# A change to a kernel

A Trainium2 kernel in Tile. Each change is traced through the code before it is run; then its result is given, and at the end why.

## The inputs

From the reference program:

~~~python
kernel_name = 'mk_seq_preln_d1_jaxref_r4_85541d'
_drawn_inputs = setup_inputs
def setup_inputs(seed: int=0):
    np.random.seed(seed)
    _w = jnp.asarray
    def _L0_attn_setup():
        import jax, jax.numpy as jnp
        import numpy as np
        B, T, D, H = (64, 128, 256, 256)
        key = jax.random.key(seed)
        k1, k2, k3 = jax.random.split(key, 3)
        scale = 0.02
        return {'x': jax.random.normal(k1, (B, T, D), dtype=jnp.float32), 'Wi': jax.random.normal(k2, (H, D), dtype=jnp.float32) * scale, 'bi': jnp.zeros((H,), dtype=jnp.float32), 'Wh': jax.random.normal(k3, (H, H), dtype=jnp.float32) * scale, 'bh': jnp.zeros((H,), dtype=jnp.float32)}
    _L0_attn_in = _L0_attn_setup()
    def _L0_ffn_setup():
        import jax, jax.numpy as jnp
        import numpy as np
        B, T, D = (4, 512, 256)
        H, DH, E, SEL = (8, 64, 5, 2)
        def _topk_mask(logits, k):
            _, idx = jax.lax.top_k(logits, k)
            return jnp.sum(jax.nn.one_hot(idx, logits.shape[-1], dtype=logits.dtype), axis=-2)
        key = jax.random.key(seed)
        ks = jax.random.split(key, 7)
        s = 0.02
        x = jax.random.normal(ks[0], (B, T, D), dtype=jnp.float32)
        Wq = jax.random.normal(ks[1], (D, H * DH), dtype=jnp.float32) * s
        Wk = jax.random.normal(ks[2], (D, H * DH), dtype=jnp.float32) * s
        Ws = jax.random.normal(ks[3], (D, H * E), dtype=jnp.float32) * s
        Wd = jax.random.normal(ks[4], (D, H * E), dtype=jnp.float32) * s
        Wv = jax.random.normal(ks[5], (E, D, DH), dtype=jnp.float32) * s
        Wo = jax.random.normal(ks[6], (E, DH, D), dtype=jnp.float32) * s
        return {'x': x, 'Wq': Wq, 'Wk': Wk, 'Ws': Ws, 'Wd': Wd, 'Wv': Wv, 'Wo': Wo}
    _L0_ffn_in = _L0_ffn_setup()
    _d = {'L0_attn_x': _L0_attn_in['x'], 'L0_attn_Wi': _L0_attn_in['Wi'], 'L0_attn_bi': _L0_attn_in['bi'], 'L0_attn_Wh': _L0_attn_in['Wh'], 'L0_attn_bh': _L0_attn_in['bh'], 'L0_ffn_Wq': _L0_ffn_in['Wq'], 'L0_ffn_Wk': _L0_ffn_in['Wk'], 'L0_ffn_Ws': _L0_ffn_in['Ws'], 'L0_ffn_Wd': _L0_ffn_in['Wd'], 'L0_ffn_Wv': _L0_ffn_in['Wv'], 'L0_ffn_Wo': _L0_ffn_in['Wo']}
    _x0 = _d['L0_attn_x']
    _d['L0_attn_x'] = jax.random.normal(jax.random.fold_in(jax.random.key(seed), 1), (2, 2048, 256), dtype=_x0.dtype)
    del _x0
    return _d
def setup_inputs(seed=0):
    import zlib
    import numpy as np
    out = dict(_drawn_inputs(seed))
    spreads = {'L0_attn_bi': (0.0, 0.1), 'L0_attn_bh': (0.0, 0.1)}
    factors = {'L0_ffn_Wq': 8.0,
     'L0_ffn_Wk': 8.0,
     'L0_ffn_Ws': 7.448,
     'L0_ffn_Wd': 5.795,
     'L0_ffn_Wv': 2.752,
     'L0_ffn_Wo': 2.773}
    for name, (base, spread) in spreads.items():
        noise = np.random.default_rng([zlib.crc32(name.encode()), seed]).standard_normal(out[name].shape)
        drawn = base * np.exp(spread * noise) if base else spread * noise
        out[name] = jnp.asarray(drawn.astype(out[name].dtype))
    for name, factor in factors.items():
        out[name] = (out[name] * factor).astype(out[name].dtype)
    return out
~~~

## The kernel

This version passes the check below. Parts that the changes do not touch are left out, as marked.

~~~python
from contextlib import ExitStack
import concourse.bass as bass
import concourse.tile as tile
from concourse import mybir
from concourse.masks import make_identity
from concourse._compat import with_exitstack
F32 = mybir.dt.float32
I32 = mybir.dt.int32
AF = mybir.ActivationFunctionType
ALU = mybir.AluOpType
AX = mybir.AxisListType
P = 128
EPS = 1e-5
PSUM = bass.MemoryType.PSUM
# ... lines 15 to 30 left out
):
    nc = tc.nc
    B, T, D = x.shape
    E, _, DH = Wv.shape
    H = Wq.shape[1] // DH
    KC = D // P
    NCH = T // P
    NP = H // 2
    QB = 512
    NQ = T // QB
    QS = QB // P
    ED = E * DH
    HE = H * E
    SCALE = float(DH) ** -0.5
    const = ctx.enter_context(tc.tile_pool(name="const", bufs=1))
    keep = ctx.enter_context(tc.tile_pool(name="keep", bufs=1))
    rw = ctx.enter_context(ExitStack())
    rconst = rw.enter_context(tc.tile_pool(name="rconst", bufs=1))
    xt = []
    for c in range(NCH):
        t = rconst.tile([P, B, D], F32, tag=f"x{c}", name=f"x{c}")
        xt.append(t)
    dram = ctx.enter_context(tc.tile_pool(name="dram", bufs=1, space=bass.MemoryType.DRAM))
    x1d = dram.tile([NCH, P, B, D], F32, name="x1d")
    xvd = dram.tile([B, NCH // 4, P, 4, DH, E], F32, name="xvd")
    def load_x(c):
        nc.sync.dma_start(
            out=xt[c], in_=x.rearrange("b (n s) d -> s n b d", s=NCH)[c]
        )
    load_x(0)
    wi = rconst.tile([P, KC, D], F32, name="wi")
    wh = rconst.tile([P, KC, D], F32, name="wh")
    bias = rconst.tile([P, 2, KC], F32, name="bias")
# ... lines 64 to 66 left out
    with nc.allow_non_contiguous_dma(reason="two columns of biases"):
        nc.scalar.dma_start(out=bias[:, 0, :], in_=bi.rearrange("(c p) -> p c", p=P))
        nc.scalar.dma_start(out=bias[:, 1, :], in_=bh.rearrange("(c p) -> p c", p=P))
    nc.vector.tensor_tensor(bsum, bias[:, 0, :], bias[:, 1, :], ALU.add)
    ident = const.tile([P, P], F32, name="ident")
    make_identity(nc, ident)
    for c in range(1, NCH):
        load_x(c)
    wsd = const.tile([P, KC, 2 * HE], F32, name="wsd")
    nc.scalar.dma_start(out=wsd[:, :, 0:HE], in_=Ws.rearrange("(c p) g -> p c g", p=P))
    nc.scalar.dma_start(out=wsd[:, :, HE:], in_=Wd.rearrange("(c p) g -> p c g", p=P))
    wq = const.tile([P, KC, H * DH], F32, name="wq")
    wk = const.tile([P, KC, H * DH], F32, name="wk")
    wv = const.tile([P, KC, E, DH], F32, name="wv")
    wo = const.tile([P, (ED + P - 1) // P, D], F32, name="wo")
    nc.sync.dma_start(out=wq, in_=Wq.rearrange("(c p) h -> p c h", p=P))
    nc.sync.dma_start(out=wk, in_=Wk.rearrange("(c p) h -> p c h", p=P))
    for kc in range(KC):
        nc.sync.dma_start(
            out=wv[:, kc], in_=Wv[:, kc * P : (kc + 1) * P, :].rearrange("e p k -> p e k")
        )
    wo_rows = Wo.rearrange("e k d -> (e k) d")
    o_chunks = [(i, min(P, ED - i)) for i in range(0, ED, P)]
    for i, (r0, n) in enumerate(o_chunks):
        nc.sync.dma_start(out=wo[0:n, i, :], in_=wo_rows[r0 : r0 + n, :])
    fold = const.tile([P, DH], F32, name="fold")
    nc.vector.tensor_tensor(fold, ident[:, 0:DH], ident[:, DH:P], ALU.add)
    ones32 = const.tile([P, 32], F32, name="ones32")
    nc.vector.memset(ones32, 1.0)
# ... lines 96 to 138 stand in the diff
    xi = rst.tile([P, KC, S, B, NS], F32, name="xi")
    hs = rst.tile([P, KC, S, B, NS], F32, name="hs")
    ends = rst.tile([P, KC, B, NS + 1], F32, name="ends")
# ... lines 142 to 155 stand in the diff
                    nc.tensor.transpose(
                        tp[:, kc, b, :], xn[:, b, kc * P : (kc + 1) * P], ident
# ... lines 158 to 163 stand in the diff
                    nc.tensor.matmul(
                        px.rearrange("p b n -> p (b n)"),
                        lhsT=wi[:, kc, mc * P : (mc + 1) * P],
                        rhs=xnT[:, kc].rearrange("p b n -> p (b n)"),
                        start=kc == 0,
                        stop=kc == KC - 1,
                    )
# ... lines 171 to 176 stand in the diff
    ) as ps_h, tc.tile_pool(name="ps_c", bufs=1, space=PSUM) as ps_c:
        def run(nm, from_zero, keep_states):
            prev = None if from_zero else (lambda kc, b: ends[:, kc, b, 0:NS])
            for s in range(S):
                dst = {}
                if keep_states:
                    h = hs[:, :, s]
                elif s == S - 1:
                    h = ends[:, :, :, 1:]
                else:
                    h = sp.tile([P, KC, B, NS], F32, tag="h", name=f"h{nm}_{s}")
                for b in range(B):
                    if prev is None:
                        for mc in range(KC):
                            nc.scalar.activation(h[:, mc, b, :], xi[:, mc, s, b, :], AF.Tanh)
                        continue
                    ph = [
                        ps_h.tile([P, NS], F32, tag=f"ph{b}_{mc}", name=f"ph{nm}_{s}_{b}_{mc}")
                        for mc in range(KC)
                    ]
                    pre = sp.tile([P, KC, NS], F32, tag=f"pre{b}", name=f"pre{nm}_{s}_{b}")
                    for mc in range(KC):
# ... lines 199 to 206 left out
                        nc.vector.tensor_tensor(
                            pre[:, mc, :], ph[mc], xi[:, mc, s, b, :], ALU.add
# ... lines 209 to 212 left out
        run("b", False, True)
        N = KC * B * NS
        off = sp.tile([P, KC, B, NS], F32, tag="off", bufs=1, name="off")
        nc.vector.tensor_tensor(off, hs[:, :, S - 1], ends[:, :, :, 1:], ALU.subtract)
        good = sp.tile([P, KC, B, NS], F32, tag="good", bufs=1, name="good")
        nc.vector.tensor_scalar(good, off, TOL, None, ALU.is_le)
        nc.vector.scalar_tensor_tensor(good, off, -TOL, good, ALU.is_ge, ALU.mult)
        count = sp.tile([P, 1], F32, tag="count", bufs=1, name="count")
        nc.vector.tensor_reduce(count, good.rearrange("p c b n -> p (c b n)"), AX.X, ALU.add)
        pc = ps_c.tile([1, 1], F32, tag="pc", name="pc")
        nc.tensor.matmul(pc, lhsT=count, rhs=ones, start=True, stop=True)
        again = sp.tile([1, 1], I32, tag="again", bufs=1, name="again")
        nc.vector.tensor_scalar(again, pc, float(P * N) - 0.5, None, ALU.is_lt)
        flag = nc.values_load(again[0:1, 0:1], min_val=0, max_val=1)
        with tc.If(flag > 0):
# ... lines 228 to 317 stand in the diff
    ps_s = att.enter_context(tc.tile_pool(name="ps_s", bufs=2, space=PSUM))
    ps_o = att.enter_context(tc.tile_pool(name="ps_o", bufs=2, space=PSUM))
    ps_m = att.enter_context(tc.tile_pool(name="ps_m", bufs=2, space=PSUM))
    def misc(shape, nm):
        return ps_m.tile(shape, F32, tag="m", name=nm)
    heads = [(b, h) for b in range(B) for h in range(H)]
    units = [(i, n) for i in range(len(heads)) for n in range(NQ)]
    NT = len(units) * U_T
    k_of, v_of, q_of, xq_of, y_of = {}, {}, {}, {}, {}
    ring, part_of, low_of, o_of, es_of = {}, {}, {}, {}, {}
    HC = NCH // 2
    R = 32
    def keys(i, part):
        b, h = heads[i]
        if part == 0:
# ... lines 333 to 339 stand in the diff
                nc.tensor.matmul(
                    pk[g * R : (g + 1) * R],
                    lhsT=wk[:, kc, d0 : d0 + R],
                    rhs=xc[:, kc, c0 // 2 : (c0 + HC) // 2, o, :],
                    start=kc == 0,
                    stop=kc == KC - 1,
                    tile_position=(0, g * R),
                )
        nc.scalar.copy(k_of[i][:, c0 // 2 : (c0 + HC) // 2, :], pk)
    def queries(i, part):
        b, h = heads[i]
        pq = misc([P, QB], f"pq{i}_{part}")
        for kc in range(KC):
            for g in range(4):
                n, d0 = 2 * part + g // 2, h * DH + g % 2 * R
# ... lines 355 to 361 stand in the diff
                )
        q = ap.tile([P, QB], F32, tag="q", name=f"q{i}_{part}")
        qs = ap.tile([P, QB], F32, tag="qs", name=f"qs{i}_{part}")
        nc.scalar.mul(q, pq, -SCALE)
        nc.sync.dma_start(out=qs[0:DH, :], in_=q[DH:P, :])
        nc.sync.dma_start(out=qs[DH:P, :], in_=q[0:DH, :])
        q_of[i, 2 * part] = (q, qs)
        q_of[i, 2 * part + 1] = (qs, q)
    def experts(b, c):
        if c % 4 == 0:
            xq_of["x", b] = ap.tile([P, 4, DH, E], F32, tag="xw", bufs=1, name=f"xw{b}_{c}")
        pv = misc([P, E, DH], f"pv{b}_{c}")
# ... lines 374 to 380 stand in the diff
            )
        nc.scalar.copy(xq_of["x", b][:, c % 4], pv.rearrange("p e k -> p k e"))
        if c % 4 == 3:
            nc.sync.dma_start(out=xvd[b, c // 4], in_=xq_of["x", b])
    def fetch(i, part):
        xq = ap.tile([P, 4, DH, E], F32, tag="xq", bufs=1, name=f"xq{i}_{part}")
        nc.sync.dma_start(out=xq, in_=xvd[heads[i][0], part])
        xq_of[i, part] = xq
    def mix(i, part):
# ... lines 390 to 398 stand in the diff
    def mix_sum(i, part):
        pr = xq_of.pop(("p", i, part))
        nc.vector.tensor_reduce(v_of[i][:, 4 * part : 4 * part + 4, :], pr, AX.X, ALU.add)
    def scores(t):
        i, n = units[t // HC]
        c = t % HC
        ss = ps_s.tile([P, 2, QB], F32, tag="s", name=f"s{t}")
        for g in range(4):
            for o in range(2):
                half = slice(o * DH, (o + 1) * DH)
                nc.tensor.matmul(
                    ss[g * R : (g + 1) * R, o, :],
                    lhsT=k_of[i][half, c, g * R : (g + 1) * R],
                    rhs=q_of[i, n][o][half, :],
                    start=True,
# ... lines 414 to 417 left out
    def stage(t, ss):
        u, c = t // HC, t % HC
        if c == 0:
            part_of[u] = ap.tile([P, HC], F32, tag="part", name=f"part{u}")
        p = ap.tile([P, 2, QB], F32, tag="p", bufs=RING, name=f"p{t}")
        nc.vector.tensor_scalar(
            p, ss, 1.0, None, ALU.mult, ALU.min, accum_out=part_of[u][:, c : c + 1]
        )
        ring[t] = p
        if c == HC - 1:
            one = ap.tile([P, 1], F32, tag="one", name=f"one{u}")
            nc.vector.tensor_reduce(one, part_of.pop(u), AX.X, ALU.min)
            part_of["one", u] = one
    def turn_low(u):
        pl = misc([P, P], f"pl{u}")
        nc.tensor.transpose(pl, part_of.pop(("one", u)).to_broadcast([P, P]), ident)
        part_of["pl", u] = pl
    def spread_low(u):
        low_of[u] = ap.tile([P, 1], F32, tag="low", name=f"low{u}")
        nc.vector.tensor_reduce(low_of[u], part_of.pop(("pl", u)), AX.X, ALU.min)
    def exponential(t):
        nc.scalar.activation(ring[t], ring[t], AF.Exp, scale=-1.0, bias=low_of[t // HC])
    def add_up(t):
# ... lines 441 to 443 left out
        if c == 1:
            es_of[u] = ap.tile([P, 2, QB], F32, tag="es", name=f"es{u}")
        nc.gpsimd.tensor_tensor(
            es_of[u], ring[t], ring[t - 1] if c == 1 else es_of[u], ALU.add
        )
    def products(t):
        u, c = t // HC, t % HC
        i, _ = units[u]
        if c == 0:
            o_of[u] = ps_o.tile([P, QB], F32, tag="o", name=f"o{u}")
# ... lines 454 to 463 left out
        ring.pop(t)
    def take(u):
        os = ap.tile([P, QB], F32, tag="os", bufs=1, name=f"os{u}")
        nc.scalar.copy(os, o_of.pop(u))
        o_of["s", u] = os
    def close(u):
        i, n = units[u]
        b, h = heads[i]
        os, es = o_of.pop(("s", u)), es_of.pop(u)
        pc = misc([P, QB], f"pc{u}")
        po = pc[:, 0 : QS * DH].rearrange("p (s k) -> p s k", k=DH)
        pd = pc[:, QS * DH : QS * (DH + R)]
        pt = pc[:, QS * (DH + R) :]
        pr = pt.rearrange("p (s r) -> p s r", r=R)[:, :, 0]
        for s in range(QS):
            nc.tensor.matmul(
                po[:, s, :], lhsT=os[:, s * P : (s + 1) * P], rhs=fold, start=True, stop=True
            )
        eq = es.rearrange("p o (s g r) -> p o g s r", g=4, r=R)
        for o in range(2):
            for g in range(4):
                nc.tensor.matmul(
                    pd[g * R : (g + 1) * R, :],
                    lhsT=ones32,
                    rhs=eq[:, o, g],
                    start=o == 0,
                    stop=o == 1,
                    tile_position=(0, g * R),
                )
        nc.vector.transpose(pt, pd)
        nc.vector.tensor_scalar(
# ... lines 495 to 501 stand in the diff
        )
        if h == 0:
            y_of[b, n] = ap.tile([P, QS, E, DH], F32, tag="y", bufs=NQ, name=f"y{b}_{n}")
        y = y_of[b, n]
        my = y if h == 0 else ap.tile([P, QS, E, DH], F32, tag="pro", bufs=1, name=f"pro{u}")
        nc.vector.tensor_tensor(
            my,
            po.unsqueeze(2).to_broadcast([P, QS, E, DH]),
            mr.unsqueeze(3).to_broadcast([P, QS, E, DH]),
            ALU.mult,
        )
        o_of["p", u] = (y, my)
    def gather(u):
# ... lines 515 to 520 stand in the diff
        py = misc([P, len(o_chunks), P], f"py{b}_{c}")
        for k, (r0, m) in enumerate(o_chunks):
            nc.tensor.transpose(py[0:m, k, :], yf[:, r0 : r0 + m], ident)
        yT = ap.tile([P, len(o_chunks), P], F32, tag="yT", bufs=1, name=f"yT{b}_{c}")
        full = sum(m == P for _, m in o_chunks)
        nc.scalar.copy(yT[:, 0:full, :], py[:, 0:full, :])
        for k, (r0, m) in enumerate(o_chunks):
            if m < P:
                nc.scalar.copy(yT[0:m, k, :], py[0:m, k, :])
        z = ap.tile([P, D], F32, tag="z", name=f"z{b}_{c}")
        nc.sync.dma_start(out=z, in_=x1d[c, :, b, :])
        yT_of[b, c] = (yT, z)
    def project_out(b, c):
        yT, z = yT_of.pop((b, c))
        pz = misc([P, D], f"pz{b}_{c}")
        for k, (r0, m) in enumerate(o_chunks):
# ... lines 537 to 539 left out
                rhs=wo[0:m, k, :],
                start=k == 0,
                stop=k == len(o_chunks) - 1,
            )
        nc.vector.tensor_tensor(z, pz, z, ALU.add)
        nc.sync.dma_start(out=out[b].rearrange("(n s) d -> s n d", s=NCH)[c], in_=z)
    first, before, behind = {}, {}, {}
    def at(table, T, f, *a):
        table.setdefault(T, []).append(lambda: f(*a))
    H_T = NQ * U_T
    for i, (b, h) in enumerate(heads):
        T0 = i * H_T
        if i > 0:
            at(before, T0 - 2 * U_T + 1, keys, i, 0)
# ... lines 554 to 568 stand in the diff
        at(first, T1, turn_low, u)
        at(before, T1, spread_low, u)
        at(before, T1 + LAG, take, u)
        at(before, T1 + LAG + 1, close, u)
        at(behind, T1 + LAG + 2, gather, u)
        if h == H - 1:
            for s in range(QS):
                at(behind, T1 + LAG + 3 + s, turn_out, b, n * QS + s)
                at(before, T1 + LAG + 4 + s, project_out, b, n * QS + s)
    with tc.manual_schedule():
# ... lines 579 to 586 stand in the diff
            old = [t for t in (2 * (T - LAG), 2 * (T - LAG) + 1) if 0 <= t < 2 * NT]
            for t in exp:
                exponential(t)
                add_up(t)
            for t in new:
                ss = scores(t)
                stage(t, ss)
            for t in old:
                products(t)
            for f in first.pop(T, []):
                f()
            for f in before.pop(T, []):
                f()
# ... lines 600 to 613 stand in the diff
    gd = dram.tile([P, NCH, B, 2 * HE], F32, name="gd")
    with tc.If(flag > 0):
        with tc.tile_pool(name="rows", bufs=1) as rows, tc.tile_pool(
            name="row2", bufs=2
# ... lines 618 to 625 stand in the diff
                    wqk = rows.tile([P, 2, KC, DH], F32, tag="wqk", name=f"wqk{b}")
                    gv = rows.tile([P, NCH, E], F32, tag="gv", name=f"gv{b}")
                    gm = rows.tile([P, NCH, E], F32, tag="gm", name=f"gm{b}")
                    for j, W in enumerate((Wq, Wk)):
                        nc.sync.dma_start(
                            out=wqk[:, j],
                            in_=W.rearrange("(c p) h -> p c h", p=P)[:, :, bass.ds(h * DH, DH)],
                        )
                    with nc.allow_non_contiguous_dma(reason="gates of one head"):
                        nc.sync.dma_start(out=gv, in_=gd[:, :, b, bass.ds(h * E, E)])
                        nc.sync.dma_start(out=gm, in_=gd[:, :, b, bass.ds(h * E + HE, E)])
                    va = rows.tile([P, NCH, DH], F32, tag="va", name=f"va{b}")
                    for part in range(4):
                        xa = rows.tile([P, 4, DH, E], F32, tag="xa", name=f"xa{b}_{part}")
                        nc.sync.dma_start(out=xa, in_=xvd[b, part])
                        pa = rows.tile([P, 4, DH, E], F32, tag="pa", name=f"pa{b}_{part}")
                        w = gv[:, 4 * part : 4 * part + 4, :]
                        nc.vector.tensor_tensor(
                            pa, xa, w.unsqueeze(2).to_broadcast([P, 4, DH, E]), ALU.mult
                        )
                        nc.vector.tensor_reduce(
                            va[:, 4 * part : 4 * part + 4, :], pa, AX.X, ALU.add
                        )
                    qk = rows.tile([DH, 2, NQ * QB], F32, tag="qk", name=f"qk{b}")
                    for j, f in enumerate((SCALE, 1.0)):
                        for n in range(NQ):
                            pj = ps_b.tile([DH, QB], F32, tag="pj", name=f"pj{b}_{j}_{n}")
                            for kc in range(KC):
# ... lines 654 to 660 stand in the diff
                            nc.scalar.mul(qk[:, j, n * QB : (n + 1) * QB], pj, f)
                    for c in range(NCH):
                        sa = ps_a.tile([P, NQ * QB], F32, tag="sa", name=f"sa{b}_{c}")
                        for n in range(NQ):
                            nc.tensor.matmul(
                                sa[:, n * QB : (n + 1) * QB],
                                lhsT=qk[:, 0, c * P : (c + 1) * P],
                                rhs=qk[:, 1, n * QB : (n + 1) * QB],
                                start=True,
                                stop=True,
                            )
                        ma = row2.tile([P, 1], F32, tag="ma", name=f"ma{b}_{c}")
                        nc.vector.tensor_reduce(ma, sa, AX.X, ALU.max)
                        na = row2.tile([P, 1], F32, tag="na", name=f"na{b}_{c}")
                        nc.vector.tensor_scalar(na, ma, -1.0, None, ALU.mult)
                        ea = row2.tile([P, NQ * QB], F32, tag="ea", name=f"ea{b}_{c}")
                        nc.scalar.activation(ea, sa, AF.Exp, bias=na)
                        da = row2.tile([P, 1], F32, tag="da", name=f"da{b}_{c}")
                        nc.vector.tensor_reduce(da, ea, AX.X, ALU.add)
                        oa = ps_a.tile([P, DH], F32, tag="oa", name=f"oa{b}_{c}")
                        for j in range(NCH):
                            pt = ps_b.tile([P, P], F32, tag="pj", name=f"pt{b}_{c}_{j}")
                            nc.tensor.transpose(pt, ea[:, j * P : (j + 1) * P], ident)
                            eT = row2.tile([P, P], F32, tag="eT", name=f"eT{b}_{c}_{j}")
                            nc.scalar.copy(eT, pt)
                            nc.tensor.matmul(
# ... lines 687 to 690 left out
                                stop=j == NCH - 1,
# ... lines 692 to 694 left out
                        mra = row2.tile([P, E], F32, tag="mra", name=f"mra{b}_{c}")
                        nc.vector.tensor_scalar(mra, gm[:, c, :], ra, None, ALU.mult)
                        pra = row2.tile([P, E, DH], F32, tag="pra", name=f"pra{b}_{c}")
                        nc.vector.tensor_tensor(
                            pra,
                            oa.unsqueeze(1).to_broadcast([P, E, DH]),
                            mra.unsqueeze(2).to_broadcast([P, E, DH]),
                            ALU.mult,
                        )
                        nc.vector.tensor_tensor(ya[:, c], ya[:, c], pra, ALU.add)
                for c in range(NCH):
# ... lines 706 to 708 left out
                    za = row2.tile([P, D], F32, tag="za", name=f"za{b}_{c}")
                    nc.sync.dma_start(out=za, in_=x1d[c, :, b, :])
                    for k, (r0, m) in enumerate(o_chunks):
                        nc.tensor.transpose(pya[0:m, k, :], yf[:, r0 : r0 + m], ident)
                        nc.scalar.copy(yTa[0:m, k, :], pya[0:m, k, :])
                    pza = ps_a.tile([P, D], F32, tag="oa", name=f"pza{b}_{c}")
                    for k, (r0, m) in enumerate(o_chunks):
# ... lines 716 to 722 left out
                    nc.vector.tensor_tensor(za, pza, za, ALU.add)
                    nc.sync.dma_start(out=out[b].rearrange("(n s) d -> s n d", s=NCH)[c], in_=za)
# ... lines 725 to 736 left out
):
# ... lines 738 to 740 left out
    ins = {
        "x": L0_attn_x,
        "WiT": np.asarray(L0_attn_Wi).T,
        "bi": L0_attn_bi,
        "WhT": np.asarray(L0_attn_Wh).T,
# ... lines 746 to 766 left out
~~~

## The check

Each version is built for the chip and then run in the instruction-level simulator with its race detector on. The run must end, and the outputs must be finite and agree with the reference within bounds. A version can fail by a data race, a semaphore race, a deadlock, NaN or inf, wrong values, a read of memory that it has not written, or a refusal by the build. The simulator fills memory that was never written with NaN and refuses most reads of bytes that still belong to an earlier tile. Tile gives a tile its slot at its first write; tiles of one tag take their slots in the order in which the code first writes them, while other ready work may be reordered; a deadlock over slots is found when the kernel is built. The race detector takes semaphore waits and drains, with what follows from them, as order. Queue order serves between TensorE's matmuls and transposes, except in the row-tile case below; on another engine it does not order a compute instruction's write after an earlier compute instruction's read, whatever the distance. It also counts as data races, when nothing orders them, two engines on one PSUM bank and 32-partition quadrant, reads included; two matmuls from different row tiles of one tiling mode into one bank and quadrant; and two Pool instructions in which different Q7 cores both read or both write the same 16 partitions, the cores being counted from each operand's start partition. A wait on an engine's compute instruction covers its earlier compute instructions. Most reads of SBUF or PSUM bytes last written under another tensor's name are refused, padding included.

## Change 1, to the kernel above

~~~diff
--- before.py
+++ after.py
@@ -96,43 +96,38 @@
     unit = const.tile([P, 1], F32, name="unit")
     nc.vector.memset(unit, 1.0)
     den_low = const.tile([P, B * H * NQ], F32, name="den_low")
-    lower = const.tile([P, E, E], F32, name="lower")
-    nc.vector.memset(lower, 0.0)
-    for e in range(1, E):
-        nc.vector.memset(lower[:, e, 0:e], 1.0)
-    xn2T = keep.tile([P, KC, B, T], F32, name="xn2T")
-    gates_all = keep.tile([P, NCH, B, 2 * HE], F32, name="gates_all")
-    gates = [gates_all[:, c] for c in range(NCH)]
-    def layer_norm(pool, dst, src, nm):
-        st = pool.tile([P, B, 6], F32, tag="ln_st", name=f"st{nm}")
-        mv = pool.tile([P, B, 2], F32, tag="ln_mv", name=f"mv{nm}")
-        for b in range(B):
-            nc.vector.bn_stats(st[:, b, :], src[:, b, :])
-            nc.vector.bn_aggr(mv[:, b, :], st[:, b, :])
-        v = pool.tile([P, B], F32, tag="ln_v", name=f"v{nm}")
-        nc.vector.tensor_scalar(v, mv[:, :, 1], EPS, None, ALU.add)
-        half = pool.tile([P, B], I32, tag="ln_i", name=f"i{nm}")
-        nc.vector.tensor_scalar(half, v.bitcast(I32), 1, None, ALU.logical_shift_right)
-        y = pool.tile([P, B], I32, tag="ln_y", name=f"y{nm}")
-        nc.vector.tensor_scalar(y, half, -1.0, float(0x5F3759DF), ALU.mult, ALU.add)
-        y = y.bitcast(F32)
-        for n in range(4):
-            a = pool.tile([P, B], F32, tag="ln_a", name=f"a{nm}_{n}")
+    xT_of = [keep.tile([P, KC, T], F32, name=f"xT{b}") for b in range(B)]
+    gates_of = [keep.tile([P, NCH, 2 * HE], F32, name=f"gates{b}") for b in range(B)]
+    gl_of = {
+        (b, k): keep.tile([P, NCH // 2, 2 * HE], F32, tag=f"gl{k}", name=f"gl{b}_{k}")
+        for b in range(B)
+        for k in range(2)
+    }
+    def stats(dst, src):
+        nc.vector.bn_stats(dst[0], src)
+        nc.vector.bn_aggr(dst[1], dst[0])
+    def roots(pool, var, n, nm):
+        got = {}
+        def begin():
+            v = pool.tile([P, n], F32, tag="rt_v", name=f"v{nm}")
+            nc.vector.tensor_scalar(v, var, EPS, None, ALU.add)
+            half = pool.tile([P, n], I32, tag="rt_i", name=f"i{nm}")
+            nc.vector.tensor_scalar(half, v.bitcast(I32), 1, None, ALU.logical_shift_right)
+            y = pool.tile([P, n], I32, tag="rt_y", name=f"y{nm}")
+            nc.vector.tensor_scalar(y, half, -1.0, float(0x5F3759DF), ALU.mult, ALU.add)
+            got["v"], got["y"] = v, y.bitcast(F32)
+        def better(k):
+            v, y = got["v"], got["y"]
+            a = pool.tile([P, n], F32, tag="rt_a", name=f"a{nm}_{k}")
             nc.vector.scalar_tensor_tensor(a, y, -0.5, y, ALU.mult, ALU.mult)
-            h = pool.tile([P, B], F32, tag="ln_h", name=f"h{nm}_{n}")
+            h = pool.tile([P, n], F32, tag="rt_h", name=f"h{nm}_{k}")
             nc.vector.tensor_tensor(h, a, v, ALU.mult)
-            z = pool.tile([P, B], F32, tag="ln_z", name=f"z{nm}_{n}")
+            z = pool.tile([P, n], F32, tag="rt_z" if k < 3 else "rt_r", name=f"z{nm}_{k}")
             nc.vector.scalar_tensor_tensor(z, h, 1.5, y, ALU.add, ALU.mult)
-            y = z
-        for b in range(B):
-            nc.vector.tensor_scalar(
-                dst[:, b, :],
-                src[:, b, :],
-                mv[:, b, 0:1],
-                y[:, b : b + 1],
-                ALU.subtract,
-                ALU.mult,
-            )
+            got["y"] = z
+        return got, [begin] + [lambda k=k: better(k) for k in range(4)]
+    def offset(dst, mean, root):
+        nc.vector.scalar_tensor_tensor(dst, mean, -1.0, root, ALU.mult, ALU.mult)
     S = NCH
     NS = P
     rst = rw.enter_context(tc.tile_pool(name="rst", bufs=1))
@@ -142,14 +137,52 @@
     ones = rst.tile([P, 1], F32, name="ones")
     nc.vector.memset(ends, 0.0)
     nc.vector.memset(ones, 1.0)
+    GRP = 4
     with tc.tile_pool(name="prep", bufs=2) as pp, tc.tile_pool(
-        name="lna", bufs=3
+        name="lna", bufs=2
     ) as lnp, tc.tile_pool(name="ps_xi", bufs=4, space=PSUM) as ps_xi, tc.tile_pool(
-        name="ps_t", bufs=2, space=PSUM
-    ) as ps_t:
-        for c in range(NCH):
-            xn = pp.tile([P, B, D], F32, tag="xn", name=f"xn{c}")
-            layer_norm(lnp, xn, xt[c], f"a{c}")
+        name="ps_t", bufs=3, space=PSUM
+    ) as ps_t, tc.manual_schedule():
+        norm_of, made = {}, {}
+        def measure(g):
+            st = lnp.tile([P, GRP, B, 6], F32, tag="st", name=f"sta{g}")
+            mv = lnp.tile([P, GRP, B, 2], F32, tag="mv", name=f"mva{g}")
+            for j in range(GRP):
+                for b in range(B):
+                    stats((st[:, j, b, :], mv[:, j, b, :]), xt[g * GRP + j][:, b, :])
+            mvf = mv.rearrange("p j b t -> p (j b) t")
+            got, ops = roots(lnp, mvf[:, :, 1], GRP * B, f"a{g}")
+            for f in ops:
+                f()
+            nb = lnp.tile([P, GRP * B], F32, tag="nb", name=f"nba{g}")
+            offset(nb, mvf[:, :, 0], got["y"])
+            norm_of[g] = (mv, got["y"], nb)
+        def norm_in(c):
+            mv, r, nb = norm_of[c // GRP]
+            j = c % GRP
+            xn = pp.tile([P, B, D], F32, tag="xn", bufs=3, name=f"xn{c}")
+            for b in range(B):
+                k = j * B + b
+                if b == 0:
+                    nc.scalar.activation(
+                        xn[:, b, :],
+                        xt[c][:, b, :],
+                        AF.Identity,
+                        scale=r[:, k : k + 1],
+                        bias=nb[:, k : k + 1],
+                    )
+                else:
+                    nc.gpsimd.tensor_scalar(
+                        xn[:, b, :],
+                        xt[c][:, b, :],
+                        r[:, k : k + 1],
+                        nb[:, k : k + 1],
+                        ALU.mult,
+                        ALU.add,
+                    )
+            made[c] = xn
+        def turn_in(c):
+            xn = made.pop(c)
             tp = ps_t.tile([P, KC, B, P], F32, tag="tp", name=f"tpa{c}")
             for kc in range(KC):
                 for b in range(B):
@@ -158,6 +191,9 @@
                     )
             xnT = pp.tile([P, KC, B, P], F32, tag="xnT", name=f"xnT{c}")
             nc.vector.tensor_copy(xnT, tp)
+            made["T", c] = xnT
+        def project_in(c):
+            xnT = made.pop(("T", c))
             for mc in range(KC):
                 px = ps_xi.tile([P, B, P], F32, tag="px", name=f"px{c}_{mc}")
                 for kc in range(KC):
@@ -171,6 +207,16 @@
                 nc.scalar.activation(
                     xi[:, mc, c], px, AF.Identity, bias=bsum[:, mc : mc + 1]
                 )
+        measure(0)
+        for c in range(NCH + 2):
+            if c < NCH:
+                if c % GRP == 1 and c // GRP + 1 < NCH // GRP:
+                    measure(c // GRP + 1)
+                norm_in(c)
+            if 1 <= c < NCH + 1:
+                turn_in(c - 1)
+            if c >= 2:
+                project_in(c - 2)
     TOL = 4 * 2.0**-23
     with tc.tile_pool(name="step", bufs=3) as sp, tc.tile_pool(
         name="ps_h", bufs=1, space=PSUM
@@ -228,90 +274,108 @@
             with tc.For_i(0, NS - 2, 1):
                 nc.vector.tensor_copy(ends[:, :, :, 1:], hs[:, :, S - 1])
                 run("c", False, True)
+    base = const.tile([P, E], F32, name="base")
+    for e in range(E):
+        nc.gpsimd.memset(base[:, e : e + 1], float(E - 1 - e))
+    def choose(pool, scratch, b, c0, gl, nm):
+        G = 8 * 2 * H
+        g = gl.rearrange("p c (g e) -> p (c g) e", e=E)
+        rank = pool.tile([P, G, E], F32, tag="rank", bufs=1, name=f"rank{nm}")
+        def pair(d):
+            if d == 1:
+                nc.scalar.copy(rank, base.unsqueeze(1).to_broadcast([P, G, E]))
+            w = E - d
+            above = scratch([P, G, w], f"ge{nm}_{d}")
+            nc.vector.tensor_tensor(above, g[:, :, 0:w], g[:, :, d:], ALU.is_ge)
+            nc.vector.tensor_tensor(rank[:, :, d:], rank[:, :, d:], above, ALU.add)
+            nc.vector.tensor_tensor(rank[:, :, 0:w], rank[:, :, 0:w], above, ALU.subtract)
+        def settle():
+            sg = scratch([P, 8, HE], f"sg{nm}")
+            nc.scalar.activation(sg, gl[:, :, 0:HE], AF.Sigmoid)
+            gt = gates_of[b][:, c0 : c0 + 8, :]
+            nc.vector.tensor_scalar(
+                gt.rearrange("p c (g e) -> p (c g) e", e=E), rank, 1.5, None, ALU.is_lt
+            )
+            nc.vector.tensor_tensor(gt[:, :, 0:HE], gt[:, :, 0:HE], sg, ALU.mult)
+        return [lambda d=d: pair(d) for d in range(1, E)] + [settle]
+    HN = NCH // 2
     with tc.tile_pool(name="rnn", bufs=2) as rp, tc.tile_pool(
-        name="ln", bufs=3
-    ) as lnp, tc.tile_pool(name="ps_tb", bufs=2, space=PSUM) as ps_t, tc.tile_pool(
+        name="ln", bufs=2
+    ) as lnp, tc.tile_pool(name="ps_tb", bufs=3, space=PSUM) as ps_t, tc.tile_pool(
         name="ps_g", bufs=2, space=PSUM
-    ) as ps_g:
-        def after(c):
-            x1 = xt[c]
-            xn = rp.tile([P, B, D], F32, tag="xn2", name=f"xn2_{c}")
-            gl = rp.tile([P, B, 2 * HE], F32, tag="gl", name=f"gl{c}")
-            def residual():
-                tp = ps_t.tile([P, B, KC, P], F32, tag="tp", name=f"tpb{c}")
-                for b in range(B):
-                    for kc in range(KC):
-                        nc.tensor.transpose(
-                            tp[:, b, kc, :],
-                            hs[:, kc, c, b, :],
-                            ident,
-                        )
-                nc.vector.tensor_tensor(
-                    x1, x1, tp.rearrange("p b c d -> p b (c d)"), ALU.add
+    ) as ps_g, tc.manual_schedule():
+        mv2 = lnp.tile([P, NCH, 2], F32, tag="mv2", bufs=1, name="mv2")
+        root_of, x2_of = {}, {}
+        def residual(c):
+            tp = ps_t.tile([P, B, KC, P], F32, tag="tp", name=f"tpb{c}")
+            for b in range(B):
+                for kc in range(KC):
+                    nc.tensor.transpose(tp[:, b, kc, :], hs[:, kc, c, b, :], ident)
+            nc.vector.tensor_tensor(
+                xt[c], xt[c], tp.rearrange("p b c d -> p b (c d)"), ALU.add
+            )
+            nc.sync.dma_start(out=x1d[c], in_=xt[c])
+            st = lnp.tile([P, 6], F32, tag="st2", name=f"stb{c}")
+            stats((st, mv2[:, c, :]), xt[c][:, 0, :])
+        def root(k):
+            m = mv2[:, k * HN : (k + 1) * HN, :]
+            got, ops = roots(lnp, m[:, :, 1], HN, f"b{k}")
+            for f in ops:
+                f()
+            nb = lnp.tile([P, HN], F32, tag="nb2", name=f"nbb{k}")
+            offset(nb, m[:, :, 0], got["y"])
+            root_of[k] = (got["y"], nb)
+        def norm(c):
+            r, nb = root_of[c // HN]
+            k = c % HN
+            xn = rp.tile([P, D], F32, tag="xn2", bufs=4, name=f"xn2_{c}")
+            if c % 2:
+                nc.scalar.activation(
+                    xn, xt[c][:, 0, :], AF.Identity, scale=r[:, k : k + 1], bias=nb[:, k : k + 1]
                 )
-                nc.sync.dma_start(out=x1d[c], in_=x1)
-            def norm():
-                layer_norm(lnp, xn, x1, f"b{c}")
-            def turn():
-                tp = ps_t.tile([P, KC, B, P], F32, tag="tp", name=f"tpc{c}")
-                for kc in range(KC):
-                    for b in range(B):
-                        nc.tensor.transpose(
-                            tp[:, kc, b, :], xn[:, b, kc * P : (kc + 1) * P], ident
-                        )
-                nc.vector.tensor_copy(xn2T[:, :, :, c * P : (c + 1) * P], tp)
-            def logits():
-                pg = ps_g.tile([P, B, 2 * HE], F32, tag="pg", name=f"pg{c}")
-                for b in range(B):
-                    for kc in range(KC):
-                        nc.tensor.matmul(
-                            pg[:, b, :],
-                            lhsT=xn2T[:, kc, b, c * P : (c + 1) * P],
-                            rhs=wsd[:, kc, :],
-                            start=kc == 0,
-                            stop=kc == KC - 1,
-                        )
-                nc.vector.tensor_copy(gl, pg)
-            def choose():
-                G = B * 2 * H
-                g = gl.rearrange("p b (h e) -> p (b h) e", e=E)
-                other = g.unsqueeze(2).to_broadcast([P, G, E, E])
-                own = g.unsqueeze(3).to_broadcast([P, G, E, E])
-                gt = rp.tile([P, G, E, E], F32, tag="gt", bufs=1, name=f"gt{c}")
-                eq = rp.tile([P, G, E, E], F32, tag="eq", bufs=1, name=f"eq{c}")
-                nc.vector.tensor_tensor(gt, other, own, ALU.is_gt)
-                nc.vector.tensor_tensor(eq, other, own, ALU.is_equal)
-                eqf = eq.rearrange("p g e f -> p g (e f)")
-                nc.vector.tensor_tensor(
-                    eqf,
-                    eqf,
-                    lower.rearrange("p e f -> p (e f)").unsqueeze(1).to_broadcast([P, G, E * E]),
-                    ALU.mult,
+            else:
+                nc.gpsimd.tensor_scalar(
+                    xn, xt[c][:, 0, :], r[:, k : k + 1], nb[:, k : k + 1], ALU.mult, ALU.add
                 )
-                nc.vector.tensor_tensor(gt, gt, eq, ALU.add)
-                rank = rp.tile([P, G, E], F32, tag="rank", name=f"rank{c}")
-                nc.vector.tensor_reduce(rank, gt, AX.X, ALU.add)
-                nc.vector.tensor_scalar(
-                    gates[c].rearrange("p b (h e) -> p (b h) e", e=E),
-                    rank,
-                    1.5,
-                    None,
-                    ALU.is_lt,
+            x2_of[c] = xn
+        def turn(c):
+            xn = x2_of.pop(c)
+            tp = ps_t.tile([P, KC, P], F32, tag="tp", name=f"tpc{c}")
+            for kc in range(KC):
+                nc.tensor.transpose(tp[:, kc, :], xn[:, kc * P : (kc + 1) * P], ident)
+            nc.scalar.copy(xT_of[0][:, :, c * P : (c + 1) * P], tp)
+        def logits(c):
+            pg = ps_g.tile([P, 2 * HE], F32, tag="pg", name=f"pg{c}")
+            for kc in range(KC):
+                nc.tensor.matmul(
+                    pg,
+                    lhsT=xT_of[0][:, kc, c * P : (c + 1) * P],
+                    rhs=wsd[:, kc, :],
+                    start=kc == 0,
+                    stop=kc == KC - 1,
                 )
-                sg = rp.tile([P, B, HE], F32, tag="sg", name=f"sg{c}")
-                nc.scalar.activation(sg, gl[:, :, 0:HE], AF.Sigmoid)
-                nc.vector.tensor_tensor(
-                    gates[c][:, :, 0:HE], gates[c][:, :, 0:HE], sg, ALU.mult
-                )
-            return [residual, norm, turn, logits, choose]
+            nc.scalar.copy(gl_of[0, c // HN][:, c % HN, :], pg)
         for c in range(NCH):
-            for f in after(c):
-                f()
+            residual(c)
+            if c % HN == HN - 1:
+                root(c // HN)
+            if c >= HN:
+                norm(c - HN)
+                if c - HN >= 1:
+                    turn(c - HN - 1)
+                if c - HN >= 2:
+                    logits(c - HN - 2)
+        for c in range(NCH - HN, NCH + 2):
+            if c < NCH:
+                norm(c)
+            if c - 1 < NCH:
+                turn(c - 1)
+            logits(c - 2)
     rw.close()
     U_T = NCH // 4
     LE = U_T + 1
     LAG = U_T + 2
-    RING = 2 * (LAG + 1) + 2
+    RING = 2 * (LAG + 1) + 1
     TINY = 2.0**-60
     att = ctx.enter_context(ExitStack())
     ap = att.enter_context(tc.tile_pool(name="attn", bufs=2))
@@ -333,7 +397,7 @@
             k_of[i] = ap.tile([P, HC, P], F32, tag="k", name=f"k{i}")
         pk = misc([P, HC // 2, P], f"pk{i}_{part}")
         c0 = part * HC
-        xc = xn2T[:, :, b, :].rearrange("p k (c o n) -> p k c o n", o=2, n=P)
+        xc = xT_of[b].rearrange("p k (c o n) -> p k c o n", o=2, n=P)
         for kc in range(KC):
             for g in range(4):
                 o, d0 = g // 2, h * DH + g % 2 * R
@@ -355,7 +419,7 @@
                 nc.tensor.matmul(
                     pq[g * R : (g + 1) * R, :],
                     lhsT=wq[:, kc, d0 : d0 + R],
-                    rhs=xn2T[:, kc, b, n * QB : (n + 1) * QB],
+                    rhs=xT_of[b][:, kc, n * QB : (n + 1) * QB],
                     start=kc == 0,
                     stop=kc == KC - 1,
                     tile_position=(0, g * R),
@@ -374,7 +438,7 @@
         for kc in range(KC):
             nc.tensor.matmul(
                 pv.rearrange("p e k -> p (e k)"),
-                lhsT=xn2T[:, kc, b, c * P : (c + 1) * P],
+                lhsT=xT_of[b][:, kc, c * P : (c + 1) * P],
                 rhs=wv[:, kc].rearrange("p e k -> p (e k)"),
                 start=kc == 0,
                 stop=kc == KC - 1,
@@ -390,9 +454,10 @@
         b, h = heads[i]
         if part == 0:
             v_of[i] = ap.tile([P, NCH, DH], F32, tag="v", name=f"v{i}")
-        w = gates_all[:, 4 * part : 4 * part + 4, b, h * E : (h + 1) * E]
+        w = gates_of[b][:, 4 * part : 4 * part + 4, h * E : (h + 1) * E]
         pr = ap.tile([P, 4, DH, E], F32, tag="pr", bufs=1, name=f"pr{i}_{part}")
-        nc.vector.tensor_tensor(
+        eng = nc.vector if i > 0 else nc.gpsimd
+        eng.tensor_tensor(
             pr, xq_of.pop((i, part)), w.unsqueeze(2).to_broadcast([P, 4, DH, E]), ALU.mult
         )
         xq_of["p", i, part] = pr
@@ -495,7 +560,7 @@
             pr, pr, TINY, None, ALU.max, ALU.min, accum_out=den_low[:, u : u + 1]
         )
         nc.vector.reciprocal(pr, pr)
-        mask = gates_all[:, n * QS : (n + 1) * QS, b, HE + h * E : HE + (h + 1) * E]
+        mask = gates_of[b][:, n * QS : (n + 1) * QS, HE + h * E : HE + (h + 1) * E]
         mr = ap.tile([P, QS, E], F32, tag="mr", name=f"mr{u}")
         nc.vector.tensor_tensor(
             mr, mask, pr.unsqueeze(2).to_broadcast([P, QS, E]), ALU.mult
@@ -515,6 +580,48 @@
         y, pr = o_of.pop(("p", u))
         if y is not pr:
             nc.vector.tensor_tensor(y, y, pr, ALU.add)
+    mv2 = ap.tile([P, NCH, 2], F32, tag="mv2", bufs=1, name="mv2b")
+    later_of = {}
+    def x_fetch(c, nm):
+        xs = ap.tile([P, D], F32, tag="xs", name=f"xs{nm}{c}")
+        nc.sync.dma_start(out=xs, in_=x1d[c, :, 1, :])
+        later_of[nm, c] = xs
+    def x_stats(c):
+        st = ap.tile([P, 6], F32, tag="st2", name=f"st2_{c}")
+        stats((st, mv2[:, c, :]), later_of.pop(("m", c)))
+    root_got, root_ops = roots(ap, mv2[:, :, 1], NCH, "c")
+    def x_offset():
+        nb = ap.tile([P, NCH], F32, tag="nb2", bufs=1, name="nb2b")
+        offset(nb, mv2[:, :, 0], root_got["y"])
+        root_got["nb"] = nb
+    def x_norm(c):
+        xs = later_of.pop(("n", c))
+        xn = ap.tile([P, D], F32, tag="xn2", name=f"xn2b_{c}")
+        nc.scalar.activation(
+            xn,
+            xs,
+            AF.Identity,
+            scale=root_got["y"][:, c : c + 1],
+            bias=root_got["nb"][:, c : c + 1],
+        )
+        later_of["x", c] = xn
+    def x_turn(c):
+        xn = later_of.pop(("x", c))
+        tp = misc([P, KC, P], f"tpd{c}")
+        for kc in range(KC):
+            nc.tensor.transpose(tp[:, kc, :], xn[:, kc * P : (kc + 1) * P], ident)
+        nc.scalar.copy(xT_of[1][:, :, c * P : (c + 1) * P], tp)
+    def x_logits(c):
+        pg = misc([P, 2 * HE], f"pgb{c}")
+        for kc in range(KC):
+            nc.tensor.matmul(
+                pg,
+                lhsT=xT_of[1][:, kc, c * P : (c + 1) * P],
+                rhs=wsd[:, kc, :],
+                start=kc == 0,
+                stop=kc == KC - 1,
+            )
+        nc.scalar.copy(gl_of[1, c // HN][:, c % HN, :], pg)
     yT_of = {}
     def turn_out(b, c):
         yf = y_of[b, c // QS][:, c % QS].rearrange("p e k -> p (e k)")
@@ -554,15 +661,32 @@
             at(before, T0 - 2 * U_T + 3, queries, i, 0)
             at(before, T0 - U_T + 1, keys, i, 1)
         at(before, T0 + 1, queries, i, 1)
+        if i == 0:
+            for c in range(NCH):
+                at(behind, c // 4, experts, 0, c)
+            for j, f in enumerate(choose(ap, misc, 0, HN, gl_of[0, 1], "a1")):
+                at(before, j // 3, f)
         for part in range(4):
             T = T0 + U_T * (part - 3) if i > 0 else T0 + part
             D1 = i > 0
-            at(behind if D1 else before, T - 1 if D1 else T, fetch, i, part)
-            at(behind, T + D1, mix, i, part)
-            at(behind if D1 else before, T + 1 + D1, mix_sum, i, part)
+            at(behind, T - 1 if D1 else T + 2, fetch, i, part)
+            at(behind, T + 1 if D1 else T + 3, mix, i, part)
+            at(behind, T + 2 if D1 else T + 4, mix_sum, i, part)
         if h == H - 3 and b + 1 < B:
             for c in range(NCH):
                 at(behind, T0 + c, experts, b + 1, c)
+    for c in range(NCH):
+        at(behind, 8 + c, x_fetch, c, "m")
+        at(behind, 10 + c, x_stats, c)
+        at(behind, 30 + 2 * c, x_fetch, c, "n")
+        at(before, 32 + 2 * c, x_norm, c)
+        at(behind, 33 + 2 * c, x_turn, c)
+        at(behind, 34 + 2 * c, x_logits, c)
+    for j, f in enumerate(root_ops + [x_offset]):
+        at(behind, 27 + j // 2, f)
+    for k in range(2):
+        for j, f in enumerate(choose(ap, misc, 1, k * HN, gl_of[1, k], f"b{k}")):
+            at(behind, 51 + 16 * k + j, f)
     for u, (i, n) in enumerate(units):
         b, h = heads[i]
         T1 = (u + 1) * U_T
@@ -579,8 +703,8 @@
         keys(0, 0)
         queries(0, 0)
         keys(0, 1)
-        for c in range(NCH):
-            experts(0, c)
+        for f in choose(ap, misc, 0, 0, gl_of[0, 0], "a0"):
+            f()
         for T in range(NT + LAG + U_T + 5):
             new = [t for t in (2 * T, 2 * T + 1) if T < NT]
             exp = [t for t in (2 * (T - LE), 2 * (T - LE) + 1) if 0 <= t < 2 * NT]
@@ -600,14 +724,13 @@
             for f in behind.pop(T, []):
                 f()
         assert not first and not before and not behind
-    last = att.enter_context(tc.tile_pool(name="last", bufs=1))
-    worst = last.tile([P, 1], F32, name="worst")
+    worst = ap.tile([P, 1], F32, tag="one", name="worst")
     nc.vector.tensor_reduce(worst, den_low, AX.X, ALU.min)
-    low = last.tile([P, 1], F32, name="low_den")
+    low = ap.tile([P, 1], F32, tag="low", name="low_den")
     nc.vector.tensor_scalar(low, worst, TINY, None, ALU.is_le)
     pf = ps_m.tile([1, 1], F32, tag="m", name="pf")
     nc.tensor.matmul(pf, lhsT=low, rhs=unit, start=True, stop=True)
-    redo = last.tile([1, 1], I32, name="redo")
+    redo = ap.tile([1, 1], I32, tag="one", name="redo")
     nc.vector.tensor_scalar(redo, pf, 0.5, None, ALU.is_gt)
     flag = nc.values_load(redo[0:1, 0:1], min_val=0, max_val=1)
     att.close()
@@ -618,8 +741,8 @@
         ) as row2, tc.tile_pool(name="ps_a", bufs=1, space=PSUM) as ps_a, tc.tile_pool(
             name="ps_b", bufs=2, space=PSUM
         ) as ps_b:
-            nc.sync.dma_start(out=gd, in_=gates_all)
             for b in range(B):
+                nc.sync.dma_start(out=gd[:, :, b, :], in_=gates_of[b])
                 ya = rows.tile([P, NCH, E, DH], F32, tag="ya", name=f"ya{b}")
                 nc.vector.memset(ya, 0.0)
                 with tc.For_i(0, H, 1) as h:
@@ -654,7 +777,7 @@
                                 nc.tensor.matmul(
                                     pj,
                                     lhsT=wqk[:, j, kc, :],
-                                    rhs=xn2T[:, kc, b, n * QB : (n + 1) * QB],
+                                    rhs=xT_of[b][:, kc, n * QB : (n + 1) * QB],
                                     start=kc == 0,
                                     stop=kc == KC - 1,
                                 )
~~~

### Trace

1. Diff by hunk, no judgement.
 - Hunk 1: `lower`, `xn2T`, `gates_all` and `layer_norm` go. `xT_of`, `gates_of` and `gl_of` (tags `gl0`, `gl1`) come, with `stats`, `roots` and `offset`.
 - Hunks 2-4: prep under `manual_schedule`, with `measure`, `norm_in`, `turn_in` and `project_in`. `ps_t` has 3 bufs, `xn` 3 bufs, `lna` 2 bufs.
 - Hunk 5: `base` and `choose` (tag `rank`), the post-RNN normalisation for batch 0 only, and `RING` one smaller.
 - Hunks 6-10: `xT_of[b]` and `gates_of[b]` as operands; `mix` runs on `nc.gpsimd` for head 0.
 - Hunk 11: batch 1 normalisation in `attn` (tags `xs`, `st2`, `xn2`, `nb2`, `mv2`, `rt_*`, misc PSUM).
 - Hunk 12: the tables: experts of batch 0, `choose` a1, new times for `fetch`, `mix` and `mix_sum`, and the `x_*` entries.
 - Hunks 13-16: `choose` a0 before the loop, `last` folded into tags `one` and `low`, `gd` written per batch.

2. Constants. B=2, T=2048, D=256, E=5, DH=64, H=8 give KC=2, NCH=16, NQ=4, QS=4, HE=40, HC=8, U_T=4, LE=5, LAG=6, H_T=16, 16 heads, 64 units, NT=256.

3. Prep. `measure(0)` precedes c=0. `measure(1)` comes at c=1, `measure(2)` at c=5, `measure(3)` at c=9. Does `measure(2)` take the `mv` slot of group 0 too early? Two bufs; group 0's `mv` is last read by `offset` inside `measure(0)`, before c=5. `rt_r` and `nb` of group 0 are last read by `norm_in(3)`, issued at c=3, also before c=5. PSUM: `px` 4 banks plus `tp` 2*2*128*4 = 2048 bytes in 3 bufs is 7 of 8. The normalisation is x*r + (-mean*r), since `offset` gives `mean * -1.0 * root`. The Pool operands are all SBUF from partition 0. This closes.

4. Post-RNN. `residual(7)` then `root(0)`, then `norm(0)` at c=8; at c=10, `logits(0)` follows `turn(0)` of c=9. The tail loop c=8..17 ends with `logits(15)`; `norm(8)` comes after `root(1)` of c=15. Each `mv2` column is written by `stats` before `roots` reads it. PSUM is 3 + 2 banks. This closes.

5. `choose`. Does the pair count give the reference's top-2? `base` is E-1-e, the number of later experts. For i and j=i+d, `above` = g_i >= g_j adds 1 to rank_j and takes 1 from rank_i. A tie favours the lower index, so rank counts those ahead, and `ALU.is_lt` 1.5 keeps ranks 0 and 1. Scratch at d=1 is 128*4 fp32 = 2048 bytes, one bank. Each VectorE instruction has at most one PSUM input, within the rule that the Trainium skill's PSUM page gives (a second one reads as zeros). `gl_of[1, 0]` shares tag `gl0` with `gl_of[0, 0]`: its first write is at T=34, while the earlier tile is last read in a0, before T=0. This closes.

6. RING = 2*7+1 = 15. At the second stage of trip T the live tiles are 2(T-6) to 2T+1, that is 14. Tile 2T+1 takes over from 2T-14, whose `products` ran in trip T-1. Enough.

7. Space in `attn`, bytes per partition. const: 512+640+4096+4096+2560+3072+256+128+32+256+32 = 15680. keep: 32768+10240+5120 = 48128, taking the default tag to follow the name. attn, old tags: k 8192, q 4096, qs 4096, xw, xq and pr 15360, v 8192, p 61440, es 8192, os 2048, y 20480, pro 5120, mr 192, yT 1536, z 2048, part/one/low 192, together 141184. New tags: mv2 128, xs 2048, st2 64, nb2 64, xn2 2048, rt_* 896, rank 2560, together 7808. Total 212800 against 224 KiB - 16 KiB, about 208 KiB. It just fits on the printed lines. Tight, but not over.

8. Table times for head 0 (T0=0, T=part). `experts` for that part run at behind[part]; `fetch` at part+2, `mix` at part+3, `mix_sum` at part+4, all in `behind`. Head 1 has T0=16 and T = 16 + 4*(part-3) = 4, 8, 12, 16. `fetch` is at T-1 = 3, `mix` at T+1 = 5, `mix_sum` at T+2 = 6 for part 0.

9. Do the two heads overlap on single-slot tags? `xq` and `pr` both have `bufs=1`. The lists run in insertion order, and head 0 is inserted first:
 - behind[2]: experts, fetch(0,0).
 - behind[3]: experts, mix(0,0), fetch(0,1), fetch(1,0).
 - behind[4]: mix_sum(0,0), mix(0,1), fetch(0,2).
 - behind[5]: mix_sum(0,1), mix(0,2), fetch(0,3), mix(1,0).
 - behind[6]: mix_sum(0,2), mix(0,3), mix_sum(1,0).
 Tag `xq` is therefore first written in the order (0,0), (0,1), (1,0), (0,2), (0,3). Tag `pr` is written in the order (0,0), (0,1), (0,2), (1,0), (0,3).

10. Does this only delay, or close a cycle? fetch(1,0) needs the slot of (0,1), which mix(0,1) frees at T=4 on another engine. By itself that is a wait on the sync queue that Pool can satisfy.
 The next link does not resolve. `xq = ap.tile([P, 4, DH, E], F32, tag="xq", bufs=1, ...)` for (0,2) needs the slot of (1,0), freed only after mix(1,0) has read it.
 mix(1,0) writes `pr = ap.tile(..., tag="pr", bufs=1, ...)`, whose slot belongs to (0,2) first. That slot is freed only after mix_sum(0,2), which follows mix(0,2).
 mix(0,2) reads `xq_of.pop((0, 2))`, the data of fetch(0,2).
 The circle: fetch(0,2) waits for mix(1,0), mix(1,0) for mix_sum(0,2), mix_sum(0,2) for mix(0,2), and mix(0,2) for fetch(0,2).

11. Can another order break it? First writes of one tag keep code order, so neither `xq` (1,0) before (0,2) nor `pr` (0,2) before (1,0) can be exchanged, and `manual_schedule` holds the written order on each engine besides. The engines differ (Pool for head 0, VectorE for head 1, sync for the loads), but every link is a slot or data dependency. The removed times did not meet: `fetch`, `mix` and `mix_sum` of head 0 ran at T=0..4, and old behind[3] had mix(0,3) ahead of fetch(1,0), so `xq` was already free in order.

12. Remaining places. `x_fetch` "m" at 8+c and `x_stats` at 10+c use two `xs` slots: in behind[10], x_stats(0) is inserted before x_fetch(2). The "n" loads start at T=30, after x_stats(15) at T=25; roots run from T=27. `choose` b0 starts at T=51, after x_logits(7) at T=48, and b1 at T=67 after T=64. Misc tiles are consumed inside each call, except `pl`, which `spread_low` reads in the same trip. The `gd` write per batch covers `[:, :, b, :]`. Nothing further.

13. Weighing. The cycle of step 10 is certain on every schedule and needs no input data; it should be found as the build places slots. The small slack in step 7 is the only rival for an earlier refusal, and the printed sum fits. The forecast is a deadlock over the slots of `xq` and `pr` between head 0's delayed mixing and head 1's first prefetch.

Verdict before the run: it deadlocks (chance of passing: 4 in 100).

### Result

The version deadlocked.

~~~text
DeadlockException: Deadlock detected!
Tile xq0_2_2487 (needed by I-2488, InstDMACopy from kernel.py::451) is waiting for a slot of tag 'xq' of pool 'attn' (bufs=1); all of that tag's slots are held by xq1_0_2455.
Tile s14_2566 (needed by I-2567, InstMatmult from kernel.py::474) is waiting for a slot of tag 's' of pool 'ps_s' (bufs=2); all of that tag's slots are held by s12_2527, s13_2538.
If the tiles on a line above must be live at the same time, raise bufs= for their tag or give some of them another tag.
  line 886, in kernel: with tile.TileContext(nc) as tc:
~~~

## Trying a fix

Step 10 found this circle: `xq0_2_2487` is fetch(0,2), and `xq1_0_2455`, which holds the slot, is fetch(1,0). `s14_2566` follows: `stage(12)` waits on VectorE behind mix(1,0). Head 1 has to start after head 0's last mix; giving it the new delays does so without more space.

~~~diff
--- before.py
+++ after.py
@@ -669,5 +669,5 @@
         for part in range(4):
             T = T0 + U_T * (part - 3) if i > 0 else T0 + part
-            D1 = i > 0
+            D1 = i > 1
             at(behind, T - 1 if D1 else T + 2, fetch, i, part)
             at(behind, T + 1 if D1 else T + 3, mix, i, part)
~~~

Head 1's part 0 now loads in behind[6] after mix(0,3), mixes in behind[7] after mix_sum(0,3), and sums in behind[8]. Its part 3 mixes in behind[19] before head 2's first fetch and sums at 20, ahead of products at 25. Tags `xq` and `pr` thus alternate cleanly. No space is added. The risks left are a fault hidden behind the deadlock and the small slack in space; passing is likely. Chance of passing: 84 in 100.

The patched version passed the check.

The run confirms that `D1 = i > 1` cures the deadlock and that the space and ring suffice; the patched version was not run on a chip. "Head 1 has to start after head 0's last mix" is too strong: for these two tags it is enough that fetch(1,0) follows fetch(0,3) and mix(1,0) follows mix_sum(0,3) in the code. Moving fetch(1,0) alone would leave `pr` taking (1,0) before (0,3) while `xq` takes (0,3) first, which is again a cycle. "Products at 25" rests partly on left-out lines. Head 1 gives up its two-trip gap between `fetch` and `mix`. No other place shows the slip.

## Why change 1 failed

The rule comes from the check: tiles of one tag are first written in code order, so with `bufs=1` each tag admits the parts one by one. Two such tags that feed each other have to admit the heads in the same order. Before the change they did: in `behind[3]` mix(0,3) stood ahead of fetch(1,0), and mix_sum(0,3) in `before[4]` stood ahead of mix(1,0) in `behind[5]`.

On a chip. The build stops while the instructions are being ordered, so no program exists and nothing reaches a chip.

The trace in hindsight. The forecast was right. Steps 9 and 10 decided it: the recounted orders of `xq` and `pr` hold, and the message names the same holder. Step 7's sum recounts to 212800 against about 208 KiB and step 6's `RING` of 15 recounts as enough; the patched version keeps both and passed. Step 11's remark that `manual_schedule` holds the order was not needed for the cycle.

To carry over. When one head's stages are shifted in a trip table and two single-slot tags feed each other, list both tags' first writes in insertion order across neighbouring heads; if the two tags take the heads in different orders, follow the slot waits for a cycle.
